# A change to a kernel

A Trainium2 kernel in raw Bass. Each change is traced through the code before it is run; then its result is given, and at the end why.

## The inputs

From the reference program:

~~~python
kernel_name = 'mk_adaln_ffn_d2_seqx_r8_380e8b'
~~~

The reference program's inputs, by name, type and shape:

~~~text
x: float32 [128, 32, 512]
cond_128: float32 [128, 128]
fside_S_0: float32 [32]
L0_cond_W0: float32 [128, 128]
L0_cond_b0: float32 [128]
L0_cond_W1: float32 [128, 128]
L0_cond_b1: float32 [128]
L0_cond_W2: float32 [128, 8]
L0_cond_b2: float32 [8]
L0_cond_weight: float32 [8, 32, 32, 1]
L0_cond_bias_k: float32 [8, 32]
L0_ffn_W_base: float32 [512, 512]
L0_ffn_b_base: float32 [512]
L0_ffn_lora_A: float32 [16, 8, 512]
L0_ffn_lora_B: float32 [16, 512, 8]
L0_ffn_router_W: float32 [16, 512]
L0_ffn_router_b: float32 [16]
L0_ffn_domain_prior: float32 [16]
L0_ffn_active: int32 [4]
L1_cond_weight: float32 [32, 8, 9]
L1_cond_c_weight: float32 [32, 128]
L1_ffn_base_W: float32 [512, 512]
L1_ffn_gate_W: float32 [28, 512]
L1_ffn_lora_A: float32 [28, 8, 512]
L1_ffn_lora_B: float32 [28, 512, 8]
~~~

## The kernel

This version passes the check below. Parts that the changes do not touch are left out, as marked.

~~~python
import numpy as np
import concourse.bass as bass
from concourse import mybir
from contextlib import ExitStack
P = 128
BATCH, CH, D = 128, 32, 512
BT = P // CH
NT = BATCH // BT
HC = D // P
NPH, NQ = 4, D // 4
GROUPS, GC, TAPS = 4, 8, 9
CG = BT * GROUPS
WIN = 12
KIM = WIN * GC
KC = KIM + BT
NQP = NQ + 2
E0, ACT0, R = 16, 4, 8
L0N = ACT0 * R
ZS = R + 1
Z0N = ACT0 * ZS
E1 = 28
L1N = E1 * R
H1N = L1N + E1
HB = L1N // 2
K1 = HB
K0 = 3 * L0N + 5
MK = 8
UA = 3
PHASED_OUT = True
SCALING = 2.0
EPS = 1e-12
UNROLL, LAG = 4, 2
C_COND, C_W0, C_W1, C_W2, C_B2, C_B0, C_B1, C_FS, C_CW = 0, 128, 256, 384, 392, 400, 401, 402, 434
C_END = C_CW + CH
class Tile:
    def __init__(self, i, c):
        self.i, self.c = i, c
    def __add__(self, n):
        return Tile(self.i, self.c + n)
    def n(self):
        return self.c if self.i is None else self.i * UNROLL + self.c
    def mod(self, m):
        return self.c % m
    def over(self, m):
        return self.c // m if self.i is None else self.i * (UNROLL // m) + self.c // m
    def count(self, of=1, part=1):
        return self.c * of + part if self.i is None else self.i * (UNROLL * of) + (self.c * of + part)
    def live(self):
        return self.i is not None or 0 <= self.c < NT
def steps(engine, step, first, last, loop_from, loops):
    for c in range(first, loop_from):
        step(Tile(None, c))
    with engine.Fori(0, loops) as i:
        for u in range(UNROLL):
            step(Tile(i, loop_from + u))
    for c in range(loop_from + loops * UNROLL, last + 1):
        step(Tile(None, c))
def build(nc, x, xt, pack, kw, rows_a, rows_b, router, active, b_base, w0, w1, a1, b1, wc, out):
    f32, f32r, i32, u32 = mybir.dt.float32, mybir.dt.float32r, mybir.dt.int32, mybir.dt.uint32
    ALU = mybir.AluOpType
    ACT = mybir.ActivationFunctionType
    X = mybir.AxisListType.X
    ctx = ExitStack()
    with ctx:
        def sb(name, shape, dt=f32):
            return ctx.enter_context(nc.sbuf_tensor(name, shape, dt))
        def pb(name, banks=1):
            return ctx.enter_context(nc.psum_tensor(name, [P, banks * 512], f32))
        def sem(name):
            return ctx.enter_context(nc.semaphore(name))
        scratch = nc.dram_tensor("x1_scratch", (NT, P, NPH, NQP), f32, kind="Internal").ap()
        pack_sb = sb("pack_sb", [P, C_END])
        kw_sb = sb("kw_sb", [MK, CH * CH + CH])
        rows_sb = sb("rows_sb", [P, HC, E0, ZS])
        b1_sb = sb("b1_sb", [K1, 2, D])
        rt_sb = sb("rt_sb", [1, 2, E0])
        act_sb = sb("act_sb", [1, ACT0], i32)
        b0_raw = sb("b0_raw", [K0, D])
        w_sb = sb("w_sb", [P, HC, D])
        a1_sb = sb("a1_sb", [P, HC, H1N])
        wc_sb = sb("wc_sb", [KC, 2, GROUPS, NPH * GC])
        w0_hi = sb("w0_hi", [P, HC, Z0N + D], f32r)
        w0_lo = sb("w0_lo", [P, HC, Z0N + D], f32r)
# ... lines 84 to 93 left out
        ident = sb("ident", [P, P])
        ident_r = sb("ident_r", [P, P], f32r)
# ... lines 96 to 102 left out
        m2 = sb("m2", [P, BATCH])
        am = sb("am", [P, MK])
        am_max = sb("am_max", [P, 1])
        am_exp = sb("am_exp", [P, MK])
        am_sum = sb("am_sum", [P, 1])
        am_rec = sb("am_rec", [P, 1])
        att = sb("att", [P, MK])
        att_t = sb("att_t", [MK, BATCH])
        beta0 = sb("beta0", [P, NT])
        beta1 = sb("beta1", [P, CH])
        beta1_rows = sb("beta1_rows", [KC, NT, CH])
        beta5 = sb("beta5", [P, NT, 5])
        rs0 = sb("rs0", [P, Z0N])
        prior = sb("prior", [1, E0])
# ... lines 117 to 122 left out
        xt_sb = sb("xt_sb", [P, 4, HC * P])
        xt_hi = sb("xt_hi", [P, 2, HC * P], f32r)
# ... lines 125 to 159 left out
        p_u, p_y0, p_chy, p_t = pb("p_u", 2), pb("p_y0", 2), pb("p_chy", 3), pb("p_t")
        p_cv, p_h1, p_y1 = p_chy[:, 0:512], p_chy[:, 512:1024], p_chy[:, 1024:1536]
        p_mix = p_chy[:, 512:1536]
        p_g1t = p_t[0:K1, 0:2 * P].rearrange("p (a n) -> p a n", a=2)
        p_g0t = p_t[0:K0, 2 * P:3 * P]
        NY = D // 2
        ZA, ZB, ZE = 512 - Z0N - NY, 512, 512 + NY
        HALVES = {"a": (slice(ZA, ZB), slice(0, Z0N + NY)), "b": (slice(ZB, ZE), slice(Z0N + NY, Z0N + D))}
        p_z0 = p_y0[:, ZA:ZA + Z0N]
        p_x1 = p_y0[:, ZA + Z0N:ZE]
        ld_pack, ld_kw, ld_rows_a, ld_rows_b, ld_rt = sem("ld_pack"), sem("ld_kw"), sem("ld_rows_a"), sem("ld_rows_b"), sem("ld_rt")
# ... lines 171 to 174 left out
        xt_loaded = [sem(f"xt_loaded{n}") for n in range(4)]
# ... lines 176 to 178 left out
        zeroed_id, ident_done, ones_done = sem("zeroed_id"), sem("ident_done"), sem("ones_done")
        iotas_done, mix_zeroed, x1_padded = sem("iotas_done"), sem("mix_zeroed"), sem("x1_padded")
        batch_rows_done, lomask_0, lomask_1, lomask_2, lomask_done = sem("batch_rows_done"), sem("lomask_0"), sem("lomask_1"), sem("lomask_2"), sem("lomask_done")
        u1_mm, m1_done = sem("u1_mm"), sem("m1_done")
        u2_mm, m2_done = sem("u2_mm"), sem("m2_done")
        am_mm, am_done, am_max_done, am_exp_done = sem("am_mm"), sem("am_done"), sem("am_max_done"), sem("am_exp_done")
        am_rec_done, att_done, att_t_mm, att_t_done = sem("am_rec_done"), sem("att_done"), sem("att_t_mm"), sem("att_t_done")
        beta1_mm, beta1_done, beta0_mm, beta0_done = sem("beta1_mm"), sem("beta1_done"), sem("beta0_mm"), sem("beta0_done")
        beta1_moved, wc_beta_done = sem("beta1_moved"), sem("wc_beta_done")
        mix_mm, mix_act_done, mix_dve_done = sem("mix_mm"), sem("mix_act_done"), sem("mix_dve_done")
        raw_act_done, raw_dve_done, mix_rest_done = sem("raw_act_done"), sem("raw_dve_done"), sem("mix_rest_done")
        iota_e_done, a0_done, a0_hi_done, a0_lo_done = sem("iota_e_done"), sem("a0_done"), sem("a0_hi_done"), sem("a0_lo_done")
        ident_r_done = sem("ident_r_done")
        ones_r_done, w0_hi_dve, rsw0_mm, rsw0_done = sem("ones_r_done"), sem("w0_hi_dve"), sem("rsw0_mm"), sem("rsw0_done")
# ... lines 193 to 197 left out
        zrow_mm, rs0_done, vlog_done, vall_done = sem("zrow_mm"), sem("rs0_done"), sem("vlog_done"), sem("vall_done")
# ... lines 199 to 201 left out
        xt_hi_done, xt_lo_done, mixt_hi_done, mixt_lo_done = sem("xt_hi_done"), sem("xt_lo_done"), sem("mixt_hi_done"), sem("mixt_lo_done")
# ... lines 203 to 218 left out
        block = ctx.enter_context(nc.Block())
        def is_last(tile):
            return tile.i is None and tile.c == NT - 1
        def at(tile, c):
            return tile.i is None and tile.c == c
        def y1_bank(tile):
            return p_u[:, 0:512] if is_last(tile) else p_y1
        def after(eng, semaphore, tile, ahead=0, of=1, part=1):
            t = tile + ahead
            if t.live():
                eng.wait_ge(semaphore, t.count(of, part))
        def after_dma(eng, semaphores, tile, ahead=0, count=16):
            t = tile + ahead
            if t.live():
                m = len(semaphores)
                eng.wait_ge(semaphores[t.mod(m)], (t.over(m) + 1) * count)
        p_mlp, p_rs0, p_vrow = p_y0[:, 512:512 + P], p_y0[:, 640:640 + Z0N], p_y0[:, 680:680 + ACT0]
        p_am, p_att, p_beta0 = p_t[:, 0:MK], p_t[0:MK, P:2 * P], p_t[:, 2 * P:2 * P + NT]
        p_beta1, p_rsw0 = p_cv[:, 0:CH], p_cv
        def by_phases(a):
            return a[:].rearrange("p (a r o) -> p a r o", r=NPH, o=GC)
        def by_group(a):
            return a.rearrange("p r (a o) -> p a r o", o=GC)
        def mix_blocks(tiles, n, b):
            rows = slice(b * CH, (b + 1) * CH)
            return (mix[rows, tiles, b * CH + n:(b + 1) * CH:BT],
                    p_mix[n * CH:(n + 1) * CH, :].rearrange("p (m t b) -> p t b m", b=BT, t=NT)[:, tiles, b])
        RAW = CH // BT * BATCH // 2
        def raw_blocks(n, b):
            rows = slice(b * CH, (b + 1) * CH)
            return (mix[rows, REST, b * CH + n:(b + 1) * CH:BT],
                    mix_raw[n * CH:(n + 1) * CH, :].rearrange("p (m t b) -> p t b m", b=BT, t=NT)[:, REST, b])
        def by_slot(z):
            return z.rearrange("p (s n) -> p s n", n=ZS)
        FIRST, REST = slice(0, UNROLL), slice(UNROLL, NT)
        W0_ORDER = (0, 2, 1, 3)
        MIX_FIRST, MIX_REST = BT * BT // 2, BT * BT
        @block.sync
        def _(sp):
            def load_w0(c):
                sp.dma_start(w_sb[:, c, :], w0[:, c * D:(c + 1) * D]).then_inc(ld_w0[c], 16)
            def load_xt(t):
                sp.dma_start(xt_sb[:, t % 4, :], xt[t]).then_inc(xt_loaded[t % 4], 16)
            sp.dma_start(pack_sb[:], pack).then_inc(ld_pack, 16)
            sp.dma_start(act_sb[:], active).then_inc(ld_act, 16)
            sp.dma_start(kw_sb[:], kw).then_inc(ld_kw, 16)
            load_xt(0)
            for c in W0_ORDER:
# ... lines 267 to 275 left out
            for n in range(2):
                sp.dma_start(b0_raw[3 * L0N + 3 + n:3 * L0N + 4 + n], b_base).then_inc(copied_b, 16)
            sp.dma_start(x_sb[:, 0, :], x_v[0]).then_inc(x_loaded[0], 16)
            sp.dma_start(a1_sb[:], a1.rearrange("p (c n) -> p c n", c=HC)).then_inc(ld_a1, 16)
            load_xt(3)
            sp.wait_ge(beta1_done, 1)
            for b in range(BT):
                sp.dma_start(beta1_rows[KIM + b:KIM + b + 1], beta1[b:BATCH:BT, :]).then_inc(beta1_moved, 16)
            sp.wait_ge(ld_rows_b, 16 * ACT0)
            for n in range(1, 3):
                sp.dma_start(b0_raw[n * L0N:(n + 1) * L0N], b0_raw[0:L0N]).then_inc(copied_b, 16)
            sp.dma_start(x_sb[:, 1, :], x_v[1]).then_inc(x_loaded[1], 16)
            for n in range(2):
# ... lines 289 to 295 left out
            def step(s):
                if (s + -1).live():
                    v = s + -1
                    after_dma(sp, x1_stored, v)
                    after(sp, cv_mm, v, -2)
                    for j in range(WIN // NPH):
                        rows = slice(j * NPH * GC, (j + 1) * NPH * GC)
                        sp.dma_start(win[rows, v.mod(2)], windows[v.n()][:, :, j:j + NQ]).then_inc(win_loaded[v.mod(2)], 16)
                if (s + 2).live():
                    after(sp, x1_done, s, -2)
                    sp.dma_start(x_sb[:, (s + 2).mod(4), :], x_v[(s + 2).n()]).then_inc(x_loaded[(s + 2).mod(4)], 16)
                if (s + 5).live():
                    t = s + 5
                    after(sp, xt_lo_done, t, -4)
                    sp.dma_start(xt_sb[:, t.mod(4), :], xt[t.n()]).then_inc(xt_loaded[t.mod(4)], 16)
                if (s + -3).live():
                    v = s + -3
                    after(sp, y_done, v)
                    sp.dma_start(out_v[v.n()], y_sb[:, v.mod(2), :]).then_inc(y_stored[v.mod(2)], 16)
                if s.live():
                    after(sp, x1_done, s)
                    sp.dma_start(scratch[s.n()], x1[:, s.mod(4)]).then_inc(x1_stored[s.mod(4)], 16)
# ... lines 318 to 321 left out
        def _(pool):
# ... lines 323 to 361 left out
            def step(s):
                if s.live():
                    if at(s, 0):
                        pool.wait_ge(beta5_done, 1)
                    after(pool, wc_beta_done, s, -1)
                    after(pool, g0_tr, s, -1)
                    pool.tensor_copy(g0s[:, 3 * L0N:K0], beta5[:, s.n(), :]).then_inc(g0_beta_done, 1)
                    if at(s, 1):
                        pool.wait_ge(raw_act_done, 1)
                        pool.wait_ge(raw_dve_done, 1)
                        pool.wait_ge(mix_zeroed, NT // UNROLL)
                    if at(s, 1) or at(s, 2):
                        pool.wait_ge(g0_beta_done, s.c + 1)
                        for n in range(2 * s.c - 2, 2 * s.c):
                            for b in range(BT):
                                pool.tensor_copy(*raw_blocks(n, b)).then_inc(mix_rest_done, 1)
                                pool.wait_ge(mix_rest_done, n * BT + b + 1)
                if s.live():
                    if at(s, 0):
                        pool.wait_ge(beta1_moved, 16 * BT)
                    if at(s, 1) or at(s, 2):
                        pool.wait_ge(mix_rest_done, MIX_REST // 2 * s.c)
                    after(pool, g0_beta_done, s)
                    after(pool, cv_mm, s, -2)
                    pool.tensor_copy(wc_sb[KIM:KC, s.mod(2)].rearrange("b g (r o) -> b g r o", r=NPH),
                                     beta1_rows[KIM:KC, s.n(), :].rearrange("b (g o) -> b g o", g=GROUPS).unsqueeze(2)
                                     .to_broadcast([BT, GROUPS, NPH, GC])).then_inc(wc_beta_done, 1)
            steps(pool, step, 0, NT + 1, 3, 6)
        @block.scalar
        def _(act):
            act.dma_start(rt_sb[:], router.rearrange("p (a e) -> p a e", a=2)).then_inc(ld_rt, 16)
            def xt_high(t):
                after_dma(act, xt_loaded, t)
                after(act, u_mm["a"], t, -2)
                after(act, u_mm["b"], t, -2)
                nc.scalar.copy(xt_hi[:, t.mod(2)], xt_sb[:, t.mod(4)]).then_inc(xt_hi_done, 1)
            def mix_high(t):
                if t.i is None and t.c in (0, UNROLL):
                    if t.c == 0:
                        act.wait_ge(mix_act_done, MIX_FIRST)
                        act.wait_ge(mix_dve_done, MIX_FIRST)
                    else:
                        act.wait_ge(mix_rest_done, MIX_REST)
                after(act, mixed_mm, t, -4)
                nc.scalar.copy(mix_hi[:, t.mod(4)], mix[:, t.n(), :]).then_inc(mixt_hi_done, 1)
            def u_high(t, half):
                banks, cols = HALVES[half]
                after(act, u_mm[half], t)
                after(act, mixed_mm, t, -4)
                nc.scalar.copy(u_hi[:, t.mod(4), cols], p_u[:, banks]).then_inc(u_hi_done[half], 1)
            def mix_copies(tiles, ns):
                for n in ns:
                    for b in range(BT):
                        nc.scalar.copy(*mix_blocks(tiles, n, b)).then_inc(mix_act_done, 1)
            def w0_high(c):
                act.wait_ge(ld_w0[c], 16)
                nc.scalar.copy(w0_hi[:, c, Z0N:Z0N + D], w_sb[:, c]).then_inc(w0_hi_act, 1)
            act.wait_ge(eps_done, 1)
            nc.scalar.activation(prior_log[:], prior[:], ACT.Ln).then_inc(vlog_done, 1)
            act.wait_ge(u1_mm, 1)
            nc.scalar.activation(m1[:], p_mlp, ACT.Gelu, bias=pack_sb[:, C_B0:C_B0 + 1]).then_inc(m1_done, 1)
            act.wait_ge(u2_mm, 1)
            nc.scalar.activation(m2[:], p_mlp, ACT.Gelu, bias=pack_sb[:, C_B1:C_B1 + 1]).then_inc(m2_done, 1)
            act.wait_ge(am_max_done, 1)
            nc.scalar.activation(am_exp[:], am[:], ACT.Exp, bias=am_max[:], accum_out=am_sum[:]).then_inc(am_exp_done, 1)
            w0_high(1)
            w0_high(3)
            first, second, third = (Tile(None, t) for t in range(3))
            xt_high(second)
            act.wait_ge(a0_done, ACT0)
            nc.scalar.copy(w0_hi[:, :, 0:Z0N], a0[:]).then_inc(a0_hi_done, 1)
            u_high(first, "b")
            act.wait_ge(mix_zeroed, 1)
            act.wait_ge(mix_mm, 1)
            mix_copies(FIRST, range(BT // 2))
            u_high(first, "a")
            mix_high(first)
            xt_high(third)
            mix_high(second)
            nc.scalar.copy(mix_raw[:, 0:RAW], p_mix[:, 0:RAW]).then_inc(raw_act_done, 1)
            act.wait_ge(rsw0_mm, 1)
            nc.scalar.copy(b0_raw[3 * L0N:3 * L0N + 3], p_rsw0[3 * L0N:3 * L0N + 3]).then_inc(rsw0_done, 1)
            def step(s):
                if (s + -3).live():
                    after(act, g1_tr, s, -3)
                    nc.scalar.copy(g1t_hi[:], p_g1t).then_inc(g1t_hi_done, 1)
                def c1_high(v):
                    after(act, c1_tr, v)
                    after(act, y1_mm, v, -2)
                    nc.scalar.copy(by_group(c1_hi[:, v.mod(2)]), by_phases(c1)).then_inc(c1_hi_done, 1)
                def z0_exponent(v):
                    after(act, z0_nmax_done, v)
                    nc.scalar.activation(z0_exp[:], by_slot(z0[:])[:, :, R], ACT.Exp, bias=z0_nmax[:],
                                         accum_out=z0_sum[:]).then_inc(z0_exp_done, 1)
                if at(s, 2):
                    z0_exponent(s)
                if (s + -LAG).live() and not is_last(s + -LAG):
                    c1_high(s + -LAG)
                if s.live() and not is_last(s) and not at(s, 2):
                    z0_exponent(s)
                early = at(s, 0) or at(s, 1)
                if at(s, 0):
                    act.wait_ge(rsw0_done, 1)
                    act.wait_ge(ld_rows_b, 16 * ACT0)
                    act.wait_ge(copied_b, 16 * 4)
                    nc.scalar.copy(b0_round[:], b0_raw[:]).then_inc(b0_round_done, 1)
                if not early and (s + 2).live():
                    mix_high(s + 2)
                if not early and (s + 4).live():
# ... lines 471 to 476 left out
                if s.live():
                    after(act, g0_tr, s)
                    nc.scalar.copy(g0t[:], p_g0t).then_inc(g0t_done, 1)
                if (s + -LAG).live():
                    after(act, ntop_done, s, -LAG)
# ... lines 482 to 489 left out
                if at(s, 0):
# ... lines 491 to 493 left out
                    act.wait_ge(ld_a1, 16)
                    nc.scalar.copy(a1_hi[:], a1_sb[:]).then_inc(a1_hi_done, 1)
                    mix_high(s + 2)
                    u_high(t + 1, "a")
                if at(s, 1):
                    xt_high(s + 3)
                    mix_high(s + 2)
                    act.wait_ge(ld_w1, 16)
                    nc.scalar.copy(w1_hi[:, 0:HC // 2], w_sb[:, 0:HC // 2]).then_inc(w1_hi_done, 1)
                    u_high(t + 1, "b")
                    nc.scalar.copy(w1_hi[:, HC // 2:HC], w_sb[:, HC // 2:HC]).then_inc(w1_hi_done, 1)
                    u_high(t + 1, "a")
                    xt_high(s + 4)
                if at(s, 2):
                    act.wait_ge(ld_b1, 16)
                    nc.scalar.copy(b1_hi[:], b1_sb[:]).then_inc(b1_hi_done, 1)
            steps(act, step, 0, NT + 2, 3, 6)
        @block.vector
        def _(dve):
            V = nc.vector
# ... lines 514 to 517 left out
            dve.wait_ge(ld_rt, 16)
            V.tensor_scalar(prior[:], rt_sb[:, 1], EPS, None, ALU.add).then_inc(eps_done, 1)
            def xt_low(t):
                after(dve, xt_hi_done, t)
                V.tensor_tensor(xt_lo[:, t.mod(2)], xt_sb[:, t.mod(4)], xt_hi[:, t.mod(2)].bitcast(f32),
                                ALU.subtract).then_inc(xt_lo_done, 1)
            first, second, third = (Tile(None, t) for t in range(3))
            def mix_low(t, wait=None):
                after(dve, mixt_hi_done, t)
                if wait is not None:
                    wait()
                V.tensor_tensor(mix_lo[:, t.mod(4)], mix[:, t.n(), :], mix_hi[:, t.mod(4)].bitcast(f32),
                                ALU.subtract).then_inc(mixt_lo_done, 1)
            def w0_high(c, n):
                dve.wait_ge(ld_w0[c], 16)
                V.tensor_copy(w0_hi[:, c, Z0N:Z0N + D], w_sb[:, c]).then_inc(w0_hi_dve, 1)
                dve.wait_ge(w0_hi_dve, n)
            def w0_low(c):
                V.tensor_tensor(w0_lo[:, c, Z0N:Z0N + D], w_sb[:, c], w0_hi[:, c, Z0N:Z0N + D].bitcast(f32),
                                ALU.subtract).then_inc(w0_lo_done, 1)
            def u_low(t, half):
                banks, cols = HALVES[half]
                after(dve, u_hi_done[half], t)
                V.tensor_tensor(u_lo[:, t.mod(4), cols], p_u[:, banks], u_hi[:, t.mod(4), cols].bitcast(f32),
                                ALU.subtract).then_inc(u_lo_done[half], 1)
            def mix_copies(tiles, ns):
                for n in ns:
                    for b in range(BT):
                        V.tensor_copy(*mix_blocks(tiles, n, b)).then_inc(mix_dve_done, 1)
            def w1_low(n):
                half = slice(n * HC // 2, (n + 1) * HC // 2)
                dve.wait_ge(w1_hi_done, n + 1)
                V.tensor_tensor(w1_lo[:, half], w_sb[:, half], w1_hi[:, half].bitcast(f32),
                                ALU.subtract).then_inc(w1_lo_done, 1)
            def z_rows(tiles, n):
                count = tiles.stop - tiles.start
                V.tensor_tensor(z_add[:, tiles], rs0[:].unsqueeze(1).to_broadcast([P, count, Z0N]),
                                beta0[:, tiles].unsqueeze(2).to_broadcast([P, count, Z0N]), ALU.mult).then_inc(z_mul_done, 1)
                dve.wait_ge(z_mul_done, n)
                logits = z_add[:, tiles].rearrange("p t (s n) -> p t s n", n=ZS)[:, :, :, R]
                V.tensor_tensor(logits, logits, vrow[:].unsqueeze(1).to_broadcast([P, count, ACT0]),
                                ALU.add).then_inc(z_add_done, 1)
            after_dma(dve, xt_loaded, first)
            V.tensor_copy(xt_hi[:, 0], xt_sb[:, 0]).then_inc(xt_hi_done, 1)
            dve.wait_ge(beta1_mm, 1)
            dve.wait_ge(ld_pack, 16)
            V.tensor_tensor(beta1[:], p_beta1, pack_sb[:, C_FS:C_FS + CH], ALU.add).then_inc(beta1_done, 1)
            w0_high(0, 1)
            w0_low(0)
            dve.wait_ge(am_mm, 1)
            V.tensor_tensor(am[:], p_am, pack_sb[:, C_B2:C_B2 + MK], ALU.add).then_inc(am_done, 1)
            dve.wait_ge(am_done, 1)
            V.tensor_reduce(am_max[:], am[:], X, ALU.max, negate=True).then_inc(am_max_done, 1)
            xt_low(first)
            w0_high(2, 2)
            w0_low(2)
            dve.wait_ge(am_exp_done, 1)
            V.reciprocal(am_rec[:], am_sum[:]).then_inc(am_rec_done, 1)
            dve.wait_ge(am_rec_done, 1)
            V.tensor_scalar(att[:], am_exp[:], am_rec[:], None, ALU.mult).then_inc(att_done, 1)
            dve.wait_ge(w0_hi_act, 1)
            w0_low(1)
            dve.wait_ge(att_t_mm, 1)
            V.tensor_copy(att_t[:], p_att).then_inc(att_t_done, 1)
            dve.wait_ge(w0_hi_act, 2)
            w0_low(3)
            xt_low(second)
            dve.wait_ge(a0_hi_done, 1)
            V.tensor_tensor(w0_lo[:, :, 0:Z0N], a0[:], w0_hi[:, :, 0:Z0N].bitcast(f32), ALU.subtract).then_inc(a0_lo_done, 1)
            dve.wait_ge(iotas_done, 1)
            V.tensor_copy(iota_e[:], iota_e_i[:]).then_inc(iota_e_done, 1)
            dve.wait_ge(ident_done, 1)
            V.tensor_copy(ident_r[:], ident[:]).then_inc(ident_r_done, 1)
            u_low(first, "b")
            dve.wait_ge(mix_zeroed, 1)
            dve.wait_ge(mix_mm, 1)
            mix_copies(FIRST, range(BT // 2, BT))
            u_low(first, "a")
            mix_low(first)
            dve.wait_ge(beta0_mm, 1)
            V.tensor_copy(beta0[:], p_beta0).then_inc(beta0_done, 1)
            dve.wait_ge(vrow_mm, 1)
            dve.wait_ge(zrow_mm, 1)
            V.tensor_copy(rs0[:], p_rs0).then_inc(rs0_done, 1)
            V.tensor_copy(vrow[:], p_vrow).then_inc(vrow_done, 1)
            dve.wait_ge(beta0_done, 1)
            V.tensor_copy(beta5[:, :, 0].bitcast(f32r), beta0[:]).then_inc(beta5_hi, 1)
            dve.wait_ge(rs0_done, 1)
            dve.wait_ge(vrow_done, 1)
            z_rows(FIRST, 1)
            dve.wait_ge(beta5_hi, 1)
            V.tensor_tensor(beta5[:, :, 1], beta0[:], beta5[:, :, 0], ALU.subtract).then_inc(beta5_lo, 1)
            dve.wait_ge(beta5_lo, 1)
            dve.wait_ge(beta5_ones, 1)
            V.tensor_copy(beta5[:, :, 2], beta5[:, :, 0]).then_inc(beta5_done, 1)
            V.tensor_copy(mix_raw[:, RAW:2 * RAW], p_mix[:, RAW:2 * RAW]).then_inc(raw_dve_done, 1)
            xt_low(third)
            mix_low(second)
            def step(s):
                def output(v):
                    after(dve, y1_mm, v)
                    after_dma(dve, y_stored, v, -2)
                    V.tensor_tensor(y_sb[:, v.mod(2), :].rearrange("p (f q) -> p f q", f=NPH),
                                    y1_bank(v).rearrange("p (f q) -> p f q", f=NPH), x1[:, v.mod(4), :, 1:1 + NQ],
                                    ALU.add).then_inc(y_done, 1)
                def residual(v):
                    after(dve, y0_mm, v)
                    after_dma(dve, x_loaded, v)
                    after_dma(dve, x1_stored, v, -4)
                    V.tensor_tensor(x1[:, v.mod(4), :, 1:1 + NQ], p_x1.rearrange("p (f q) -> p f q", q=NQ),
                                    x_sb[:, v.mod(4), :].rearrange("p (f q) -> p f q", f=NPH), ALU.add).then_inc(x1_done, 1)
                def c1_transposed(v):
                    after(dve, cv_mm, v)
                    after(dve, c1_hi_done, v, -1)
                    after(dve, c1_lo_done, v, -1)
                    V.transpose(c1[:], p_cv).then_inc(c1_tr, 1)
                def c1_low(v):
                    after(dve, c1_hi_done, v)
                    V.tensor_tensor(by_group(c1_lo[:, v.mod(2)]), by_phases(c1),
                                    by_group(c1_hi[:, v.mod(2)].bitcast(f32)), ALU.subtract).then_inc(c1_lo_done, 1)
                def g1t_low(v):
                    after(dve, g1t_hi_done, v)
                    V.tensor_tensor(g1t_lo[:], p_g1t, g1t_hi[:].bitcast(f32), ALU.subtract).then_inc(g1t_lo_done, 1)
                def z0_logits(v):
                    after(dve, z0_mm, v)
                    if at(v, 0):
                        dve.wait_ge(z_add_done, 1)
                    V.tensor_tensor(z0[:], p_z0, z_add[:, v.n(), :], ALU.add).then_inc(z0_done, 1)
                    after(dve, z0_done, v)
                    V.tensor_reduce(z0_nmax[:], by_slot(z0[:])[:, :, R], X, ALU.max, negate=True).then_inc(z0_nmax_done, 1)
                def g0_scaled(v):
                    after(dve, z0_exp_done, v)
                    V.reciprocal(z0_rec[:], z0_sum[:]).then_inc(z0_rec_done, 1)
                    after(dve, z0_rec_done, v)
                    V.tensor_scalar(alpha[:], z0_exp[:], z0_rec[:], SCALING, ALU.mult, ALU.mult).then_inc(alpha_done, 1)
                    after(dve, alpha_done, v)
                    V.tensor_tensor(g0[:].rearrange("p (s r) -> p s r", r=R), by_slot(z0[:])[:, :, 0:R],
                                    alpha[:].unsqueeze(2).to_broadcast([P, ACT0, R]), ALU.mult).then_inc(g0_done, 1)
                    after(dve, g0_done, v)
                    after(dve, g0_tr, v, -1)
                    V.tensor_copy(g0s[:, 0:3 * L0N].rearrange("p (a n) -> p a n", n=L0N)[:, 0:3:2, :],
                                  g0[:].unsqueeze(1).to_broadcast([P, 2, L0N])).then_inc(g0_hi_done, 1)
                    after(dve, g0_hi_done, v)
                    V.tensor_tensor(g0s[:, L0N:2 * L0N], g0[:], g0s[:, 0:L0N].bitcast(f32), ALU.subtract).then_inc(g0_lo_done, 1)
                ahead = at(s, NT - 2) or is_last(s)
                if at(s, 2):
# ... lines 664 to 713 left out
                if (s + -LAG).live():
# ... lines 715 to 739 left out
                    V.tensor_scalar(gate_a[:], iota_e[:], top_f[:, 0:1], prob[:, 0:1], ALU.is_equal, ALU.mult).then_inc(gate_a_done, 1)
                    V.tensor_scalar(gate_b[:], iota_e[:], top_f[:, 1:2], prob[:, 1:2], ALU.is_equal, ALU.mult).then_inc(gate_b_done, 1)
                    after(dve, gate_a_done, v)
                    after(dve, gate_b_done, v)
# ... lines 744 to 746 left out
                    V.tensor_tensor(g1[:].rearrange("p a (e r) -> p a e r", r=R),
                                    p_h1[:, 0:L1N].rearrange("p (a e r) -> p a e r", a=2, r=R),
                                    gate[:].rearrange("p (a e) -> p a e", a=2).unsqueeze(3).to_broadcast([P, 2, E1 // 2, R]),
                                    ALU.mult).then_inc(g1_done, 1)
                    if is_last(v + 1):
                        c1_low(v + 1)
# ... lines 753 to 762 left out
                if at(s, 2):
                    dve.wait_ge(b1_hi_done, 1)
                    V.tensor_tensor(b1_lo[:], b1_sb[:], b1_hi[:].bitcast(f32), ALU.subtract).then_inc(b1_lo_done, 1)
                    z_rows(REST, 2)
                    dve.wait_ge(z_add_done, 2)
# ... lines 768 to 770 left out
        def _(pe):
            mm = nc.tensor.matmul
            def hi_passes(psum, operands, start):
                for n, (lhs_hi, _, rhs_hi, rhs_lo) in enumerate(operands):
                    mm(psum, lhs_hi, rhs_hi, start=start and n == 0, stop=False)
                    mm(psum, lhs_hi, rhs_lo, start=False, stop=False)
            def lo_passes(psum, operands, stop):
                for n, (_, lhs_lo, rhs_hi, _) in enumerate(operands):
                    last = mm(psum, lhs_lo, rhs_hi, start=False, stop=stop and n == len(operands) - 1)
                return last
            def column_sums(psum, rows, hi, lo):
                for c in range(HC):
                    mm(psum, ones_r[:, 0:rows], hi[:, c], start=c == 0, stop=False)
                    last = mm(psum, ones_r[:, 0:rows], lo[:, c], start=False, stop=c == HC - 1)
                return last
            def u_operands(t, cols):
                slot = t.mod(2)
                return [(xt_hi[:, slot, c * P:(c + 1) * P], xt_lo[:, slot, c * P:(c + 1) * P], w0_hi[:, c, cols], w0_lo[:, c, cols])
                        for c in range(HC)]
            def u_half(t, half):
                banks, cols = HALVES[half]
                after(pe, xt_hi_done, t)
                after(pe, u_lo_done[half], t, -1)
                hi_passes(p_u[:, banks], u_operands(t, cols), True)
                after(pe, xt_lo_done, t)
                lo_passes(p_u[:, banks], u_operands(t, cols), True).then_inc(u_mm[half], 1)
            pe.wait_ge(ones_done, 1)
            for _ in range(5):
                mm(p_u[:, 0:P], ones[:], ones[:], start=True, stop=True)
            pe.wait_ge(ld_pack, 16)
            cond = pack_sb[:, C_COND:C_COND + BATCH]
            mm(p_mlp, pack_sb[:, C_W0:C_W0 + P], cond, start=True, stop=True).then_inc(u1_mm, 1)
            by_batch = [slice(b * CH, (b + 1) * CH) for b in range(BT)]
            mm(p_beta1, cond, pack_sb[:, C_CW:C_CW + CH], start=True, stop=True).then_inc(beta1_mm, 1)
            pe.wait_ge(m1_done, 1)
            mm(p_mlp, pack_sb[:, C_W1:C_W1 + P], m1[:], start=True, stop=True).then_inc(u2_mm, 1)
            pe.wait_ge(m2_done, 1)
            mm(p_am, m2[:], pack_sb[:, C_W2:C_W2 + MK], start=True, stop=True).then_inc(am_mm, 1)
            first = Tile(None, 0)
            banks, cols = HALVES["b"]
            def first_chunk(n):
                c = W0_ORDER[n]
                pe.wait_ge(w0_lo_done, n + 1)
                hi_passes(p_u[:, banks], u_operands(first, cols)[c:c + 1], n == 0)
            after(pe, xt_hi_done, first)
            first_chunk(0)
            first_chunk(1)
            pe.wait_ge(ident_done, 1)
            pe.wait_ge(att_done, 1)
            nc.tensor.transpose(p_att, att[:], ident[:]).then_inc(att_t_mm, 1)
            first_chunk(2)
            pe.wait_ge(ld_kw, 16)
            pe.wait_ge(att_t_done, 1)
            for m in range(CH // BT):
                last = mm(p_mix[:, m * BATCH:(m + 1) * BATCH], kw_sb[:, m * BT * CH:(m + 1) * BT * CH], att_t[:],
                          start=True, stop=True)
            last.then_inc(mix_mm, 1)
            first_chunk(3)
            after(pe, xt_lo_done, first)
            lo_passes(p_u[:, banks], u_operands(first, cols), True).then_inc(u_mm["b"], 1)
            pe.wait_ge(a0_lo_done, 1)
            u_half(first, "a")
            for b in range(BT):
                last = mm(p_beta0[by_batch[b]], kw_sb[:, CH * CH:CH * CH + CH],
                          att_t[:].rearrange("k (t b) -> k b t", b=BT)[:, b, :], start=True, stop=True)
            last.then_inc(beta0_mm, 1)
            pe.wait_ge(ones_r_done, 1)
            column_sums(p_rs0, P, w0_hi[:, :, 0:Z0N], w0_lo[:, :, 0:Z0N]).then_inc(zrow_mm, 1)
            pe.wait_ge(vact_done, ACT0)
            mm(p_vrow, ones[0:1, :], vact[:], start=True, stop=True).then_inc(vrow_mm, 1)
            pe.wait_ge(beta1_done, 1)
            column_sums(p_rsw0, P, w0_hi[:, :, Z0N:Z0N + D], w0_lo[:, :, Z0N:Z0N + D]).then_inc(rsw0_mm, 1)
            def step(s):
                def mixing(v):
                    slot = v.mod(4)
                    if at(v, 0):
                        pe.wait_ge(rs0_done, 1)
                        pe.wait_ge(vrow_done, 1)
                    after(pe, u_lo_done["a"], v)
                    after(pe, u_lo_done["b"], v)
                    after(pe, mixt_lo_done, v)
                    after(pe, x1_done, v, -1)
                    for half in "ab":
                        banks, cols = HALVES[half]
                        ops = [(mix_hi[:, slot], mix_lo[:, slot], u_hi[:, slot, cols], u_lo[:, slot, cols])]
                        hi_passes(p_y0[:, banks], ops, True)
                        lo_passes(p_y0[:, banks], ops, half == "a").then_inc(z0_mm if half == "a" else mixed_mm, 1)
                def transpose_g0(v):
                    after(pe, g0_lo_done, v)
                    after(pe, g0_beta_done, v)
                    if at(v, 0):
                        pe.wait_ge(beta0_done, 1)
                        pe.wait_ge(ident_r_done, 1)
                    mm(p_g0t, g0s[:], ident_r[:], start=True, stop=True).then_inc(g0_tr, 1)
                def low_rank_0(v):
                    after(pe, g0t_done, v)
                    if at(v, 0):
                        pe.wait_ge(b0_done, 1)
                    mm(p_y0[:, ZA + Z0N:ZB], g0t[:], b0_stack[:, 0:NY], start=False, stop=True, skip_group_check=True)
                    mm(p_y0[:, ZB:ZE], g0t[:], b0_stack[:, NY:D], start=False, stop=True).then_inc(y0_mm, 1)
                def conv(v):
                    after_dma(pe, win_loaded, v, 0, 16 * (WIN // NPH))
                    after(pe, c1_tr, v, -1)
                    after(pe, wc_beta_done, v)
                    if at(v, 0):
                        pe.wait_ge(ld_wc, 32)
                        pe.wait_ge(batch_rows_done, 2)
                        pe.wait_ge(rsw0_done, 1)
                    for g in range(GROUPS):
                        for j in range(P // CH):
                            rows = slice(j * CH, (j + 1) * CH)
                            last = mm(p_cv[rows, :].rearrange("p (b g m) -> p b g m", b=BT, g=GROUPS)[:, :, g], wc_sb[:, v.mod(2), g, :],
                                      win[:, v.mod(2)].rearrange("p (b g) q -> p b g q", g=GROUPS)[:, :, g, rows],
                                      start=True, stop=True)
                    last.then_inc(cv_mm, 1)
                def transpose_g1(v):
                    after(pe, g1_done, v)
                    after(pe, g1t_lo_done, v, -1)
                    for a in range(2):
                        last = nc.tensor.transpose(p_g1t[:, a, :], g1[:, a, :], ident[:])
                    last.then_inc(g1_tr, 1)
                def low_rank_1(v, between=lambda: None):
                    ranks = [(g1t_hi[:, a, :], g1t_lo[:, a, :], b1_hi[:, a, :], b1_lo[:, a, :]) for a in range(2)]
                    after(pe, g1t_hi_done, v)
                    hi_passes(y1_bank(v), ranks, False)
                    after(pe, g1t_lo_done, v)
                    between()
                    lo_passes(y1_bank(v), ranks, True).then_inc(y1_mm, 1)
                def lows_1(v):
                    lows = [(c1_hi[:, v.mod(2), c, :], c1_lo[:, v.mod(2), c, :], a1_hi[:, c, :], a1_lo[:, c, :]) for c in range(HC)]
# ... lines 901 to 909 left out
                    after(pe, c1_lo_done, v)
                    lo_passes(p_h1[:, 0:H1N], lows, True).then_inc(h1_mm, 1)
                def base_1(v, between=lambda: None):
                    full = [(c1_hi[:, v.mod(2), c, :], c1_lo[:, v.mod(2), c, :], w1_hi[:, c, :], w1_lo[:, c, :]) for c in range(HC)]
                    if at(v, 0):
                        pe.wait_ge(w1_lo_done, 2)
                    elif not is_last(v):
                        after(pe, y_done, v, -1)
                    hi_passes(y1_bank(v), full, True)
                    between()
                    lo_passes(y1_bank(v), full, False)
# ... lines 921 to 986 left out
def by_phase(a):
    return np.ascontiguousarray(a.reshape(*a.shape[:-1], NQ, NPH).swapaxes(-1, -2)).reshape(a.shape)
def lay_out(i):
# ... lines 990 to 994 left out
    pack[:, C_W2:C_W2 + MK] = i["L0_cond_W2"]
    pack[:, C_B2:C_B2 + MK] = i["L0_cond_b2"][None, :]
    pack[:, C_B0] = i["L0_cond_b0"]
    pack[:, C_B1] = i["L0_cond_b1"]
    pack[:, C_FS:C_FS + CH] = i["fside_S_0"][None, :]
    pack[:, C_CW:C_CW + CH] = i["L1_cond_c_weight"].T
    kw = np.concatenate([i["L0_cond_weight"].reshape(MK, CH * CH), i["L0_cond_bias_k"]], 1)
    rows_a = np.concatenate([i["L0_ffn_lora_A"], i["L0_ffn_router_W"][:, None, :]], 1)
    rows_a = rows_a.reshape(E0, ZS, HC, P).transpose(3, 2, 0, 1).reshape(P, -1)
    rows_b = by_phase(i["L0_ffn_lora_B"].transpose(0, 2, 1).reshape(P, D)).reshape(E0, R * D)
    router = np.concatenate([i["L0_ffn_router_b"], i["L0_ffn_domain_prior"]])[None, :]
    w0 = by_phase(i["L0_ffn_W_base"].T).reshape(HC, P, D).transpose(1, 0, 2)
    w1 = by_phase(i["L1_ffn_base_W"].T).reshape(NQ, NPH * D)
# ... lines 1008 to 1024 left out
def kernel(**inputs):
    import concourse.bacc as bacc
    from concourse.bass_utils import run_bass_kernel_spmd
    arrays = lay_out({k: np.asarray(v) for k, v in inputs.items()})
    nc = bacc.Bacc("TRN2", target_bir_lowering=False, num_devices=1)
    args = {n: nc.dram_tensor(f"in_{n}", a.shape, mybir.dt.from_np(a.dtype), kind="ExternalInput").ap()
            for n, a in arrays.items()}
    out = nc.dram_tensor("out", (BATCH, CH, D), mybir.dt.float32, kind="ExternalOutput").ap()
    build(nc, out=out, **args)
    r = run_bass_kernel_spmd(nc, [{f"in_{n}": a for n, a in arrays.items()}], core_ids=[0])
    phased = r.results[0]["out"].reshape(BATCH, CH, NPH, NQ)
    return np.ascontiguousarray(phased.swapaxes(-1, -2)).reshape(BATCH, CH, D)
~~~

## The check

Each version is built for the chip and then run in the instruction-level simulator with its race detector on. The run must end, and the outputs must be finite and agree with the reference within bounds. A version can fail by a data race, a semaphore race, a deadlock, NaN or inf, wrong values, a read of memory that it has not written, or a refusal by the build. The simulator fills memory that was never written with NaN and refuses most reads of bytes that still belong to an earlier tile.

## Change 1, to the kernel above

~~~diff
--- before.py
+++ after.py
@@ -25,6 +25,7 @@
 K1 = HB
 K0 = 3 * L0N + 5
 MK = 8
+MK3 = 3 * MK
 UA = 3
 PHASED_OUT = True
 SCALING = 2.0
@@ -70,7 +71,8 @@
             return ctx.enter_context(nc.semaphore(name))
         scratch = nc.dram_tensor("x1_scratch", (NT, P, NPH, NQP), f32, kind="Internal").ap()
         pack_sb = sb("pack_sb", [P, C_END])
-        kw_sb = sb("kw_sb", [MK, CH * CH + CH])
+        kw_sb = sb("kw_sb", [MK3, CH * CH + P])
+        kw_stack = sb("kw_stack", [MK3, CH * CH + P], f32r)
         rows_sb = sb("rows_sb", [P, HC, E0, ZS])
         b1_sb = sb("b1_sb", [K1, 2, D])
         rt_sb = sb("rt_sb", [1, 2, E0])
@@ -106,8 +108,8 @@
         am_exp = sb("am_exp", [P, MK])
         am_sum = sb("am_sum", [P, 1])
         am_rec = sb("am_rec", [P, 1])
-        att = sb("att", [P, MK])
-        att_t = sb("att_t", [MK, BATCH])
+        att_stack = sb("att_stack", [P, MK3], f32r)
+        att_t = sb("att_t", [MK3, BATCH], f32r)
         beta0 = sb("beta0", [P, NT])
         beta1 = sb("beta1", [P, CH])
         beta1_rows = sb("beta1_rows", [KC, NT, CH])
@@ -182,7 +184,8 @@
         u1_mm, m1_done = sem("u1_mm"), sem("m1_done")
         u2_mm, m2_done = sem("u2_mm"), sem("m2_done")
         am_mm, am_done, am_max_done, am_exp_done = sem("am_mm"), sem("am_done"), sem("am_max_done"), sem("am_exp_done")
-        am_rec_done, att_done, att_t_mm, att_t_done = sem("am_rec_done"), sem("att_done"), sem("att_t_mm"), sem("att_t_done")
+        am_rec_done, att_hi_done, att_lo_done = sem("am_rec_done"), sem("att_hi_done"), sem("att_lo_done")
+        kw_hi_done, kw_lo_done, att_t_mm, att_t_done = sem("kw_hi_done"), sem("kw_lo_done"), sem("att_t_mm"), sem("att_t_done")
         beta1_mm, beta1_done, beta0_mm, beta0_done = sem("beta1_mm"), sem("beta1_done"), sem("beta0_mm"), sem("beta0_done")
         beta1_moved, wc_beta_done = sem("beta1_moved"), sem("wc_beta_done")
         mix_mm, mix_act_done, mix_dve_done = sem("mix_mm"), sem("mix_act_done"), sem("mix_dve_done")
@@ -232,9 +235,10 @@
             if t.live():
                 m = len(semaphores)
                 eng.wait_ge(semaphores[t.mod(m)], (t.over(m) + 1) * count)
-        p_mlp, p_rs0, p_vrow = p_y0[:, 512:512 + P], p_y0[:, 640:640 + Z0N], p_y0[:, 680:680 + ACT0]
-        p_am, p_att, p_beta0 = p_t[:, 0:MK], p_t[0:MK, P:2 * P], p_t[:, 2 * P:2 * P + NT]
-        p_beta1, p_rsw0 = p_cv[:, 0:CH], p_cv
+        p_mlp, p_vrow = p_y0[:, 512:512 + P], p_y0[:, 680:680 + ACT0]
+        p_am, p_att, p_beta0 = p_t[:, 0:MK], p_t[0:MK3, P:2 * P], p_t[:, 2 * P:3 * P]
+        p_beta1 = p_cv[:, 0:CH]
+        p_rs0, p_rsw0 = p_cv[:, 0:Z0N], {"a": p_cv[:, Z0N:Z0N + NY], "b": p_t[:, 0:NY]}
         def by_phases(a):
             return a[:].rearrange("p (a r o) -> p a r o", r=NPH, o=GC)
         def by_group(a):
@@ -422,11 +426,12 @@
             nc.scalar.activation(m1[:], p_mlp, ACT.Gelu, bias=pack_sb[:, C_B0:C_B0 + 1]).then_inc(m1_done, 1)
             act.wait_ge(u2_mm, 1)
             nc.scalar.activation(m2[:], p_mlp, ACT.Gelu, bias=pack_sb[:, C_B1:C_B1 + 1]).then_inc(m2_done, 1)
+            first, second, third = (Tile(None, t) for t in range(3))
+            xt_high(first)
             act.wait_ge(am_max_done, 1)
             nc.scalar.activation(am_exp[:], am[:], ACT.Exp, bias=am_max[:], accum_out=am_sum[:]).then_inc(am_exp_done, 1)
             w0_high(1)
             w0_high(3)
-            first, second, third = (Tile(None, t) for t in range(3))
             xt_high(second)
             act.wait_ge(a0_done, ACT0)
             nc.scalar.copy(w0_hi[:, :, 0:Z0N], a0[:]).then_inc(a0_hi_done, 1)
@@ -439,8 +444,10 @@
             xt_high(third)
             mix_high(second)
             nc.scalar.copy(mix_raw[:, 0:RAW], p_mix[:, 0:RAW]).then_inc(raw_act_done, 1)
+            act.wait_ge(zrow_mm, 1)
+            nc.scalar.copy(b0_raw[3 * L0N:3 * L0N + 3, 0:NY], p_rsw0["a"][3 * L0N:3 * L0N + 3]).then_inc(rsw0_done, 1)
             act.wait_ge(rsw0_mm, 1)
-            nc.scalar.copy(b0_raw[3 * L0N:3 * L0N + 3], p_rsw0[3 * L0N:3 * L0N + 3]).then_inc(rsw0_done, 1)
+            nc.scalar.copy(b0_raw[3 * L0N:3 * L0N + 3, NY:D], p_rsw0["b"][3 * L0N:3 * L0N + 3]).then_inc(rsw0_done, 1)
             def step(s):
                 if (s + -3).live():
                     after(act, g1_tr, s, -3)
@@ -461,7 +468,7 @@
                     z0_exponent(s)
                 early = at(s, 0) or at(s, 1)
                 if at(s, 0):
-                    act.wait_ge(rsw0_done, 1)
+                    act.wait_ge(rsw0_done, 2)
                     act.wait_ge(ld_rows_b, 16 * ACT0)
                     act.wait_ge(copied_b, 16 * 4)
                     nc.scalar.copy(b0_round[:], b0_raw[:]).then_inc(b0_round_done, 1)
@@ -557,8 +564,12 @@
                 logits = z_add[:, tiles].rearrange("p t (s n) -> p t s n", n=ZS)[:, :, :, R]
                 V.tensor_tensor(logits, logits, vrow[:].unsqueeze(1).to_broadcast([P, count, ACT0]),
                                 ALU.add).then_inc(z_add_done, 1)
-            after_dma(dve, xt_loaded, first)
-            V.tensor_copy(xt_hi[:, 0], xt_sb[:, 0]).then_inc(xt_hi_done, 1)
+            dve.wait_ge(ident_done, 1)
+            V.tensor_copy(ident_r[:], ident[:]).then_inc(ident_r_done, 1)
+            dve.wait_ge(ld_kw, 16)
+            V.tensor_copy(kw_stack[:], kw_sb[:]).then_inc(kw_hi_done, 1)
+            dve.wait_ge(kw_hi_done, 1)
+            V.tensor_tensor(kw_stack[0:MK], kw_sb[0:MK], kw_stack[0:MK].bitcast(f32), ALU.subtract).then_inc(kw_lo_done, 1)
             dve.wait_ge(beta1_mm, 1)
             dve.wait_ge(ld_pack, 16)
             V.tensor_tensor(beta1[:], p_beta1, pack_sb[:, C_FS:C_FS + CH], ALU.add).then_inc(beta1_done, 1)
@@ -574,7 +585,11 @@
             dve.wait_ge(am_exp_done, 1)
             V.reciprocal(am_rec[:], am_sum[:]).then_inc(am_rec_done, 1)
             dve.wait_ge(am_rec_done, 1)
-            V.tensor_scalar(att[:], am_exp[:], am_rec[:], None, ALU.mult).then_inc(att_done, 1)
+            V.tensor_scalar(att_stack[:].rearrange("p (a k) -> p a k", k=MK)[:, 0:3:2, :],
+                            am_exp[:].unsqueeze(1).to_broadcast([P, 2, MK]), am_rec[:], None, ALU.mult).then_inc(att_hi_done, 1)
+            dve.wait_ge(att_hi_done, 1)
+            V.scalar_tensor_tensor(att_stack[:, MK:2 * MK], am_exp[:], am_rec[:], att_stack[:, 0:MK].bitcast(f32),
+                                   ALU.mult, ALU.subtract).then_inc(att_lo_done, 1)
             dve.wait_ge(w0_hi_act, 1)
             w0_low(1)
             dve.wait_ge(att_t_mm, 1)
@@ -586,21 +601,20 @@
             V.tensor_tensor(w0_lo[:, :, 0:Z0N], a0[:], w0_hi[:, :, 0:Z0N].bitcast(f32), ALU.subtract).then_inc(a0_lo_done, 1)
             dve.wait_ge(iotas_done, 1)
             V.tensor_copy(iota_e[:], iota_e_i[:]).then_inc(iota_e_done, 1)
-            dve.wait_ge(ident_done, 1)
-            V.tensor_copy(ident_r[:], ident[:]).then_inc(ident_r_done, 1)
+            dve.wait_ge(beta0_mm, 1)
+            for b in range(BT):
+                V.tensor_copy(beta0[b * CH:(b + 1) * CH], p_beta0[b * CH:(b + 1) * CH, b:BATCH:BT]).then_inc(beta0_done, 1)
             u_low(first, "b")
             dve.wait_ge(mix_zeroed, 1)
             dve.wait_ge(mix_mm, 1)
             mix_copies(FIRST, range(BT // 2, BT))
             u_low(first, "a")
             mix_low(first)
-            dve.wait_ge(beta0_mm, 1)
-            V.tensor_copy(beta0[:], p_beta0).then_inc(beta0_done, 1)
             dve.wait_ge(vrow_mm, 1)
             dve.wait_ge(zrow_mm, 1)
             V.tensor_copy(rs0[:], p_rs0).then_inc(rs0_done, 1)
             V.tensor_copy(vrow[:], p_vrow).then_inc(vrow_done, 1)
-            dve.wait_ge(beta0_done, 1)
+            dve.wait_ge(beta0_done, BT)
             V.tensor_copy(beta5[:, :, 0].bitcast(f32r), beta0[:]).then_inc(beta5_hi, 1)
             dve.wait_ge(rs0_done, 1)
             dve.wait_ge(vrow_done, 1)
@@ -800,7 +814,6 @@
             pe.wait_ge(ld_pack, 16)
             cond = pack_sb[:, C_COND:C_COND + BATCH]
             mm(p_mlp, pack_sb[:, C_W0:C_W0 + P], cond, start=True, stop=True).then_inc(u1_mm, 1)
-            by_batch = [slice(b * CH, (b + 1) * CH) for b in range(BT)]
             mm(p_beta1, cond, pack_sb[:, C_CW:C_CW + CH], start=True, stop=True).then_inc(beta1_mm, 1)
             pe.wait_ge(m1_done, 1)
             mm(p_mlp, pack_sb[:, C_W1:C_W1 + P], m1[:], start=True, stop=True).then_inc(u2_mm, 1)
@@ -815,31 +828,31 @@
             after(pe, xt_hi_done, first)
             first_chunk(0)
             first_chunk(1)
-            pe.wait_ge(ident_done, 1)
-            pe.wait_ge(att_done, 1)
-            nc.tensor.transpose(p_att, att[:], ident[:]).then_inc(att_t_mm, 1)
+            pe.wait_ge(ident_r_done, 1)
+            pe.wait_ge(att_lo_done, 1)
+            mm(p_att, att_stack[:], ident_r[:], start=True, stop=True).then_inc(att_t_mm, 1)
             first_chunk(2)
-            pe.wait_ge(ld_kw, 16)
+            pe.wait_ge(kw_lo_done, 1)
             pe.wait_ge(att_t_done, 1)
             for m in range(CH // BT):
-                last = mm(p_mix[:, m * BATCH:(m + 1) * BATCH], kw_sb[:, m * BT * CH:(m + 1) * BT * CH], att_t[:],
+                last = mm(p_mix[:, m * BATCH:(m + 1) * BATCH], kw_stack[:, m * BT * CH:(m + 1) * BT * CH], att_t[:],
                           start=True, stop=True)
             last.then_inc(mix_mm, 1)
+            mm(p_beta0, kw_stack[:, CH * CH:CH * CH + P], att_t[:], start=True, stop=True).then_inc(beta0_mm, 1)
             first_chunk(3)
             after(pe, xt_lo_done, first)
             lo_passes(p_u[:, banks], u_operands(first, cols), True).then_inc(u_mm["b"], 1)
             pe.wait_ge(a0_lo_done, 1)
             u_half(first, "a")
-            for b in range(BT):
-                last = mm(p_beta0[by_batch[b]], kw_sb[:, CH * CH:CH * CH + CH],
-                          att_t[:].rearrange("k (t b) -> k b t", b=BT)[:, b, :], start=True, stop=True)
-            last.then_inc(beta0_mm, 1)
             pe.wait_ge(ones_r_done, 1)
-            column_sums(p_rs0, P, w0_hi[:, :, 0:Z0N], w0_lo[:, :, 0:Z0N]).then_inc(zrow_mm, 1)
+            pe.wait_ge(beta1_done, 1)
+            _, cols = HALVES["a"]
+            column_sums(p_cv[:, 0:Z0N + NY], P, w0_hi[:, :, cols], w0_lo[:, :, cols]).then_inc(zrow_mm, 1)
             pe.wait_ge(vact_done, ACT0)
             mm(p_vrow, ones[0:1, :], vact[:], start=True, stop=True).then_inc(vrow_mm, 1)
-            pe.wait_ge(beta1_done, 1)
-            column_sums(p_rsw0, P, w0_hi[:, :, Z0N:Z0N + D], w0_lo[:, :, Z0N:Z0N + D]).then_inc(rsw0_mm, 1)
+            pe.wait_ge(beta0_done, BT)
+            _, cols = HALVES["b"]
+            column_sums(p_rsw0["b"], P, w0_hi[:, :, cols], w0_lo[:, :, cols]).then_inc(rsw0_mm, 1)
             def step(s):
                 def mixing(v):
                     slot = v.mod(4)
@@ -859,7 +872,7 @@
                     after(pe, g0_lo_done, v)
                     after(pe, g0_beta_done, v)
                     if at(v, 0):
-                        pe.wait_ge(beta0_done, 1)
+                        pe.wait_ge(beta0_done, BT)
                         pe.wait_ge(ident_r_done, 1)
                     mm(p_g0t, g0s[:], ident_r[:], start=True, stop=True).then_inc(g0_tr, 1)
                 def low_rank_0(v):
@@ -875,7 +888,7 @@
                     if at(v, 0):
                         pe.wait_ge(ld_wc, 32)
                         pe.wait_ge(batch_rows_done, 2)
-                        pe.wait_ge(rsw0_done, 1)
+                        pe.wait_ge(rsw0_done, 2)
                     for g in range(GROUPS):
                         for j in range(P // CH):
                             rows = slice(j * CH, (j + 1) * CH)
@@ -886,6 +899,8 @@
                 def transpose_g1(v):
                     after(pe, g1_done, v)
                     after(pe, g1t_lo_done, v, -1)
+                    if at(v, 0):
+                        pe.wait_ge(rsw0_done, 2)
                     for a in range(2):
                         last = nc.tensor.transpose(p_g1t[:, a, :], g1[:, a, :], ident[:])
                     last.then_inc(g1_tr, 1)
@@ -998,7 +1013,8 @@
     pack[:, C_B1] = i["L0_cond_b1"]
     pack[:, C_FS:C_FS + CH] = i["fside_S_0"][None, :]
     pack[:, C_CW:C_CW + CH] = i["L1_cond_c_weight"].T
-    kw = np.concatenate([i["L0_cond_weight"].reshape(MK, CH * CH), i["L0_cond_bias_k"]], 1)
+    kw = np.concatenate([i["L0_cond_weight"].reshape(MK, CH * CH), np.tile(i["L0_cond_bias_k"], (1, BT))], 1)
+    kw = np.tile(kw, (3, 1))
     rows_a = np.concatenate([i["L0_ffn_lora_A"], i["L0_ffn_router_W"][:, None, :]], 1)
     rows_a = rows_a.reshape(E0, ZS, HC, P).transpose(3, 2, 0, 1).reshape(P, -1)
     rows_b = by_phase(i["L0_ffn_lora_B"].transpose(0, 2, 1).reshape(P, D)).reshape(E0, R * D)
~~~

### Trace

1. The diff, hunk by hunk.
- `MK3` = 24. `kw_sb` becomes [24, 1152], and `kw_stack` is a new f32r tensor of that shape.
- `att` becomes `att_stack` [128, 24] f32r. `att_t` becomes [24, 128] f32r.
- Semaphores `att_hi_done`, `att_lo_done`, `kw_hi_done` and `kw_lo_done` are new; `att_done` goes.
- `p_att` widens to 24 rows, and `p_beta0` becomes `p_t[:, 256:384]`. `p_rs0` moves to `p_cv`, where half of `p_rsw0` stays, and the other half goes to `p_t[:, 0:256]`.
- ACT takes `xt_high(first)` and makes two `rsw0` copies; `rsw0_done` now ends at 2.
- DVE gets `ident_r` early, the kw split, the att split and four `beta0` copies.
- PE gets an f32r transpose, f32r mixing products, an earlier beta0 product, column sums by halves and new waits.
- The host tiles `kw`.

2. Stack arithmetic. `V.tensor_copy(kw_stack[:], kw_sb[:])` rounds all 24 rows, and the subtract then replaces rows 0:8 by the low part. Thus rows 0:8 are kw_lo and rows 8:24 are kw_hi. In `att_stack`, `[:, 0:3:2, :]` writes slots 0 and 2 (high); `scalar_tensor_tensor` writes slot 1 (exp·rec minus high). The contraction over 24 rows gives lo·hi + hi·lo + hi·hi. Only lo·lo is lost, the same omission as in `hi_passes` and `lo_passes`.

3. Does the in-place subtract race with its source? `dve.wait_ge(kw_hi_done, 1)` orders the copy first; input and output cover the same elements, and both inputs start at partition 0. A two-source fp32 operation runs at one element per cycle. `att_hi_done` likewise guards the slot-0 read. PE waits `kw_lo_done` and `att_lo_done`, each following its high part, so every row of both stacks is written before PE reads it.

4. Removed waits. PE no longer waits `ident_done`, `ld_kw` or `att_done`. `ident_r_done` follows DVE's wait on `ident_done`, so the later plain `ident` transpose is still covered. `kw_lo_done` follows DVE's wait on `ld_kw`.

5. Does moving the first `xt_hi` copy close a cycle? `xt_high(first)` sits after the m2 activation and before `act.wait_ge(am_max_done, 1)`. PE produces `am_mm` from `m2_done` before waiting `xt_hi_done` ≥ 1. DVE reaches `xt_low(first)` after `am_max`. There is no cycle, and ACT makes increments 1, 2 and 3 in tile order. At t=0 the `u_mm` waits refer to tile -2, which is not live.

6. Beta0. `np.tile(bias_k, (1, 4))` puts channel c at columns 1024 + 32b + c, so row 32b+c of `p_beta0` holds all 128 batches. The copy for b reads columns b, b+4, ..., b+124: 32 values, batch 4t+b. At b=3 the last column is 127, inside the tile. This equals the old `(t b) -> k b t` selection. `beta0_done` reaches 4, and the printed waits use `BT`.

7. Does DVE's early wait on `beta0_mm` deadlock? PE issues it after the mixing products, which need `att_t_done`, `kw_lo_done` and the third low chunk; DVE completes all of these earlier. PE then does `first_chunk(3)`, needing `w0_lo_done` 4, also earlier on DVE. The wait resolves without any later DVE work.

8. Column sums. `HALVES["a"]` is columns 0:292: 36 of Z0 and 256 of D. They fit the 512-column `p_cv` as rs0 0:36 and rsw0 36:292. Half b, columns 292:548, gives 256 into `p_t[:, 0:256]`. ACT writes `b0_raw` rows 96:99, columns 0:256 and 256:512, from PSUM rows 96:99. The result is the former full row, and `b0_round` waits for 2.

9. Overwrites in `p_t`. Half b covers the old `p_am` and `p_att` bytes. `p_am` was read before `am_done`, and the mixing products waited `att_t_done`. Its `start` clears the bank's bits, but `beta0_done` ≥ 4 shows that p_beta0 is finished and read. `transpose_g1(0)` waits `rsw0_done` 2. `transpose_g0(0)` writes columns 256:384, disjoint in bytes, yet in the same bank. Its g0 needs `z0_exp_done(0)`, issued on ACT after both copies; the Trainium skill's PSUM page gives ScalarE a strict FIFO queue, and PE is held until that later activation completes.

10. Overwrites in `p_cv`. The sum waits `beta1_done`, so `p_beta1` has been read. `conv(0)` waits `rsw0_done` 2. DVE's read of `p_rs0` is covered because `mixing(0)` waits `rs0_done`, and conv's window comes from x1 of that mixing.

11. Can ACT and DVE read one bank together? After `zrow_mm`, DVE copies `p_rs0` on all partitions while ACT copies `p_rsw0["a"]` rows 96:99, in bank 0 of `p_chy` and quadrant 3. No semaphore orders the two reads. The Trainium skill's PSUM page says even read against read in one bank and quadrant collides if simultaneous. The columns are disjoint and neither writes, so no value depends on their order by bytes.

12. Likely timing of that pair. After `u_high(first, "a")`, ACT still has `mix_high(first)`, `xt_high(third)`, `mix_high(second)` and a 512-column raw copy, roughly 2 µs. DVE has only `u_low(first, "a")` and `mix_low(first)` before its 36-column rs0 copy, which also needs `vrow_mm`. DVE would normally be clear before ACT arrives, unless `vact_done` is late; its producer is left out. This exposure stays open: possible, not certain.

13. Other operands. The f32r matmuls read tensors written as f32r by DVE. Contraction over 24 rows and an output of 24 rows stay in the array and one bank. SBUF grows about 5 KiB per partition; the total cannot be formed. Any `rsw0_done` or `beta0_done` waits in left-out lines are not visible.

14. Weighing. Arithmetic, shapes, counts and waits close. The riskiest new access is ACT's read of `p_rsw0["a"]` beside DVE's read of `p_rs0`: two reads of disjoint columns, probably apart in time. The main write hazards close by `pe.wait_ge(beta0_done, BT)` and `pe.wait_ge(rsw0_done, 2)`. The forecast is a pass, with a bank conflict as the principal alternative.

Verdict before the run: it passes the check (chance of passing: 68 in 100).

### Result

The version failed with a data race.

~~~text
PsumBankConflict: PSUM bank conflict (core 0): DVE READ(p_chy) and the earlier Activation READ(p_chy) both use PSUM bank 4, partitions 96-127, and nothing orders them: the earlier instruction is Activation instruction #25 and engine DVE is only synchronized with Activation instructions through #21.
Prior Instruction I-773 : ACT TensorCopy wait:S[zrow_mm]>=1 out=[dt.float32@b0_raw_set+49152:[[512, 3], [1, 256]]] in=[dt.float32@p_chy_set+147492:[[1536, 3], [1, 256]]]  update:S[rsw0_done]++1
Current Instruction I-1167 : DVE TensorCopy wait:S[zrow_mm]>=1 out=[dt.float32@rs0_set:[[36, 128], [1, 36]]] in=[dt.float32@p_chy_set:[[1536, 128], [1, 36]]]  update:S[rs0_done]++1
~~~

## Trying a fix

Step 11 found this fault. The message's Activation #25, I-773, is the `p_rsw0["a"]` copy: 147492 = 96 · 1536 + 36. I-1167 is DVE's `p_rs0` copy; both use bank 4. ACT must wait for `rs0_done`, which DVE reaches without this copy.

~~~diff
--- before.py
+++ after.py
@@ -446,4 +446,5 @@
             nc.scalar.copy(mix_raw[:, 0:RAW], p_mix[:, 0:RAW]).then_inc(raw_act_done, 1)
             act.wait_ge(zrow_mm, 1)
+            act.wait_ge(rs0_done, 1)
             nc.scalar.copy(b0_raw[3 * L0N:3 * L0N + 3, 0:NY], p_rsw0["a"][3 * L0N:3 * L0N + 3]).then_inc(rsw0_done, 1)
             act.wait_ge(rsw0_mm, 1)
~~~

`rs0_done` rises when DVE's read of `p_rs0` completes, so ACT's read of the bank comes after it. The new wait adds a path through `vrow_mm`, but ACT already depended on that through `rsw0_mm`, and DVE needs only `mix_high(first)` from ACT before it. No count or space changes. A left-out wait or a hidden second bank conflict remains the risk; a pass is more likely. Chance of passing: 80 in 100.

The patched version passed the check.

The run confirms that the added order removes the conflict, and the check found no second fault; the patched version was not run on a chip. The patch cures the fault. It gives up the overlap of the two reads, and it also holds ACT's first `b0_raw` copy behind `vrow_mm` and DVE's earlier work, where that copy waited for `zrow_mm` before. The forecast's "DVE needs only `mix_high(first)` from ACT" is false: DVE also waits for earlier ACT work, such as `u_high(first, "a")`. Nor is "ACT must wait for `rs0_done`" strictly true: a wait for `rsw0_done` ≥ 1 before DVE's `rs0` copy would also order the pair.

## Why change 1 failed

The rule that decides the case stands in the message and on the Trainium skill's PSUM page: two engines on one bank and quadrant must be ordered, even for two reads of disjoint columns. A shared wait on PE's `zrow_mm` orders each read after the sums, but not one read against the other.

In the kernel before the change, `p_rs0` lay in `p_y0` and `p_rsw0` in `p_cv`, which are different banks. By that page a chip would be harmed whenever the reads overlap: `PSUM_COLLISION` and mostly wrong read data.

The trace in hindsight. Step 11 found the exact pair, bank and quadrant, and wrote "No semaphore orders the two reads." The error is in step 12, which answered a question of order with a time estimate: "DVE would normally be clear before ACT arrives". Step 14 then ranked the pair as "probably apart in time" and forecast a pass; its claim that "waits close" is false for this pair.

The check asks for an order, so an unordered pair fails whatever its likely spacing.

Step 11's "no value depends on their order by bytes" is true of the order but misleading, because the PSUM page says colliding readers mostly get wrong data. The "roughly 2 µs" in step 12 was not derived, and step 12 itself tied DVE's arrival to `vrow_mm` and `vact_done`, so it bounded nothing. Its guess at the sequence also failed: ACT's copy waits for the sums alone, while DVE's also waits for `vrow_mm`, which PE issues after them, and the message names ACT's read as the earlier instruction. Apart from the fault, step 13's "written as f32r by DVE" holds for the new stacks but not for the column sums, since ACT writes part of `w0_hi`.

To carry over. When a change moves two PSUM results into one bank, check that any two accesses by different engines to the same bank and quadrant, reads included, are ordered by a chain of waits that starts at the completion of one and ends before the other; a shared wait on the producer, disjoint columns or an estimated time gap is no order.
